# Two transformer layers: local attention, NF4 feed-forward, cross-attention, and mixture of experts

A Trainium2 kernel in Tile, and a series of changes to it. Each change is traced through the code, then its result is given.

The sixteen 128-row tiles `xs` stay in SBUF throughout, while TensorE works through three PSUM tags: `wide`, `turned` and `summed`. In the first phase `interleave` mixes the steps of banded attention `attn(n)` with NF4 quantisation of the feed-forward weights and then with `ffn(u)`, and `ab.close()` ends its pools. The second phase opens `wcd`, `route`, `wc`, `cp` and `rp` and runs `cross(u)`, `moe_in(u)` and, after every second `u`, `router`, which scatters token rows to the DRAM tile `xb`. The `ep` loop runs 32 experts on rows of `xb` and stores to `yb`, and the `op` loop gathers six rows per token and adds them with `gates`. The waits on tiles come from the recorded accesses to each tile, and a slot is handed on when all accessors of its tile have ended.

## The inputs

The reference program's inputs, by name, type and shape:

~~~text
x: float32 [16, 128, 512]
ctx_2048: float32 [16, 128, 512]
L0_xattn_w_in: float32 [384, 128]
L0_xattn_b_in: float32 [384]
L0_xattn_w_out: float32 [128, 128]
L0_xattn_b_out: float32 [128]
L0_xattn_w_ct: float32 [128, 128]
L0_xattn_b_ct: float32 [128]
L0_ffn_weight1: bfloat16 [1408, 512]
L0_ffn_weight2: bfloat16 [1408, 512]
L0_ffn_weight3: bfloat16 [512, 1408]
L1_xattn_wq: float32 [512, 512]
L1_xattn_bq: float32 [512]
L1_xattn_wkv: float32 [1024, 512]
L1_xattn_bkv: float32 [1024]
L1_xattn_wp: float32 [512, 512]
L1_xattn_bp: float32 [512]
L1_ffn_gate_w: float32 [32, 512]
L1_ffn_bias: float32 [32]
L1_ffn_w_gate: float32 [32, 256, 512]
L1_ffn_w_up: float32 [32, 256, 512]
L1_ffn_w_down: float32 [32, 512, 256]
L1_ffn_sg: float32 [256, 512]
L1_ffn_su: float32 [256, 512]
L1_ffn_sd: float32 [512, 256]
~~~

## The kernel

This version passes the check below.

~~~python
from contextlib import ExitStack
import numpy as np
import concourse.bacc as bacc
import concourse.bass as bass
import concourse.tile as tile
from concourse import mybir
from concourse._compat import with_exitstack
from concourse.bass_utils import run_bass_kernel_spmd
from concourse.masks import make_identity
F32 = mybir.dt.float32
BF16 = mybir.dt.bfloat16
I32 = mybir.dt.int32
AF = mybir.ActivationFunctionType
ALU = mybir.AluOpType
AX = mybir.AxisListType
PSUM = bass.MemoryType.PSUM
DRAM = bass.MemoryType.DRAM
P = 128
NB = 16
D = 512
FF = 1408
NFC = FF // P
NE = 32
TOPK = 6
CAP = 192
INTER = 256
NU = NB // 2
NEG = -3.0e38
MAGIC = 12582912.0
FAR = 1048576.0
NF4_ABOVE = (
    -0.84765625, -0.609375, -0.458984375, -0.33984375, -0.2353515625, -0.138671875, -0.045654296875,
    0.039794921875, 0.1201171875, 0.203125, 0.291015625, 0.388671875, 0.5, 0.640625, 0.859375,
)
NF4_STEP = (
    0.3046875, 0.171875, 0.12890625, 0.109375, 0.1005859375, 0.09326171875, 0.09130859375,
    0.07958984375, 0.08154296875, 0.0849609375, 0.091796875, 0.103515625, 0.12109375, 0.16015625,
    0.27734375,
)
def interleave(*gens):
    live = [[g, w, 0.0] for g, w in gens]
    while live:
        entry = min(live, key=lambda e: e[2])
        entry[2] += entry[1]
        if next(entry[0], StopIteration) is StopIteration:
            live.remove(entry)
def chain(*gens):
    for g in gens:
        yield from g
@with_exitstack
def kernel_body(ctx: ExitStack, tc: tile.TileContext, t: dict, out: bass.AP):
    nc = tc.nc
    V, S, G, T = nc.vector, nc.scalar, nc.gpsimd, nc.tensor
    const = ctx.enter_context(tc.tile_pool(name="const", bufs=1))
    xpool = ctx.enter_context(tc.tile_pool(name="xpool", bufs=1))
    dram = ctx.enter_context(tc.tile_pool(name="dram", bufs=1, space=DRAM))
    ps_s = ctx.enter_context(tc.tile_pool(name="ps_s", bufs=2, space=PSUM))
    ps_t = ctx.enter_context(tc.tile_pool(name="ps_t", bufs=2, space=PSUM))
    ps_m = ctx.enter_context(tc.tile_pool(name="ps_m", bufs=2, space=PSUM))
    stat = ctx.enter_context(tc.tile_pool(name="stat", bufs=6))
    def wide():
        return ps_s.tile([P, 2, 512], F32, tag="wide", name="wide")
    def turned(dtype=F32):
        return ps_t.tile([P, 4, P], dtype, tag="turned", name="turned")
    def summed():
        return ps_m.tile([P, 512], F32, tag="summed", name="summed")
    ident = const.tile([P, P], F32, name="ident")
    make_identity(nc, ident)
    ident16 = const.tile([P, P], BF16, name="ident16")
    V.tensor_copy(ident16, ident)
    ones = const.tile([P, P], F32, name="ones")
    G.memset(ones, 1.0)
    before = const.tile([P, P], F32, name="before")
    G.memset(before, 1.0)
    G.affine_select(
        out=before, in_=before, compare_op=ALU.is_gt, fill=0.0, base=0, pattern=[[1, P]], channel_multiplier=-1
    )
    band = const.tile([P, 256], F32, name="band")
    G.memset(band, 0.0)
    G.affine_select(
        out=band, in_=band, compare_op=ALU.is_ge, fill=NEG, base=0, pattern=[[1, 256]], channel_multiplier=-1
    )
    G.affine_select(
        out=band, in_=band, compare_op=ALU.is_ge, fill=NEG, base=P, pattern=[[-1, 256]], channel_multiplier=1
    )
    minus_half = const.tile([P, 1], F32, name="minus_half")
    G.memset(minus_half, -0.5)
    xs = []
    for n in range(NB):
        xt = xpool.tile([P, D], F32, name=f"x{n}")
        nc.sync.dma_start(out=xt, in_=t["x"][n])
        xs.append(xt)
    def load(pool, name, shape, dtype=F32, view=None, queue=None):
        w = pool.tile(shape, dtype, name=f"{name}_sb")
        (queue or nc.scalar).dma_start(out=w, in_=view if view is not None else t[name])
        return w
    def layernorm(dst, src):
        st = stat.tile([P, 6], F32, name="bn_st")
        V.bn_stats(st, src)
        mv = stat.tile([P, 2], F32, name="bn_mv")
        V.bn_aggr(mv, st)
        ve = stat.tile([P, 1], F32, name="bn_ve")
        G.tensor_scalar(ve, mv[:, 1:2], 1e-5, None, ALU.add)
        rstd = stat.tile([P, 1], F32, name="bn_rstd")
        G.tensor_tensor(rstd, ve, minus_half, ALU.pow)
        V.tensor_scalar(dst, src, mv[:, 0:1], rstd, ALU.subtract, ALU.mult)
    def turn4(dst, src, copy):
        tp = turned()
        for c in range(4):
            T.transpose(tp[:, c, :], src[:, c * P : (c + 1) * P], ident)
        copy(dst, tp)
    def qdq(dst, src):
        am = stat.tile([P, 1], F32, name="q_am")
        V.tensor_reduce(am, src, AX.X, ALU.max, apply_absolute_value=True)
        s = stat.tile([P, 1], F32, name="q_s")
        V.tensor_scalar(s, am, 1.0 / 127.0, 1e-8, ALU.mult, ALU.max)
        rs = stat.tile([P, 1], F32, name="q_rs")
        V.reciprocal(rs, s)
        V.tensor_scalar(dst, src, rs, MAGIC, ALU.mult, ALU.add)
        V.tensor_scalar(dst, dst, -MAGIC, 127.0, ALU.add, ALU.min)
        V.tensor_scalar(dst, dst, -127.0, s, ALU.max, ALU.mult)
    def expert_weights(w):
        gate = w[:, : 2 * D].rearrange("p (c i) -> p c i", c=4)
        up = w[:, 2 * D : 4 * D].rearrange("p (c i) -> p c i", c=4)
        down = w[:, 4 * D :].rearrange("p (c i) -> p c i", c=2)
        return gate, up, down
    def silu_mul(dst, a, b, pool, name):
        th = pool.tile(list(a.shape), F32, name=name)
        S.activation(th, a, AF.Tanh, scale=0.5)
        V.scalar_tensor_tensor(th, th, 1.0, a, ALU.add, ALU.mult)
        V.scalar_tensor_tensor(dst, th, 0.5, b, ALU.mult, ALU.mult)
    def glu(dst, wg, wu, x, N, pool):
        ps = wide()
        for m, w in enumerate((wg, wu)):
            for i in range(2):
                for c in range(4):
                    T.matmul(
                        ps[:, m, i * N : (i + 1) * N], lhsT=w[:, c, i * P : (i + 1) * P], rhs=x[:, c, :],
                        start=(c == 0), stop=(c == 3),
                    )
        a, b = (ps[:, m, : 2 * N].rearrange("p (i n) -> p i n", i=2) for m in range(2))
        silu_mul(dst, a, b, pool, "glu_th")
    ab = ctx.enter_context(ExitStack())
    wab = ab.enter_context(tc.tile_pool(name="wab", bufs=1))
    act = ab.enter_context(tc.tile_pool(name="act", bufs=2))
    wqk = load(wab, "wqk", [P, 4, P])
    bqk = load(wab, "bqk", [P, 4])
    wv0 = load(wab, "wv0", [P, P])
    bv0 = load(wab, "bv0", [P, P])
    wo0 = load(wab, "wo0", [P, P])
    bo0 = load(wab, "bo0", [P, 1])
    wct = load(wab, "wct", [P, P])
    bct = load(wab, "bct", [P, 1])
    w1t = wab.tile([P, 4, FF], F32, name="w1t")
    w2t = wab.tile([P, 4, FF], F32, name="w2t")
    w3t = wab.tile([P, NFC, D], F32, name="w3t")
    def attn(n):
        xt = xs[n]
        enc = act.tile([P, D], F32, name="enc")
        nc.sync.dma_start(out=enc, in_=t["ctx"][n])
        xn = act.tile([P, D], F32, name="xn")
        layernorm(xn, xt)
        qk = act.tile([P, 4, D], F32, name="qk")
        for m in range(4):
            pq = summed()
            T.matmul(pq, lhsT=wqk[:, m, :], rhs=xn, start=True, stop=True)
            if m % 2 == 0:
                S.activation(qk[:, m, :], pq, AF.Identity, bias=bqk[:, m : m + 1])
            else:
                V.tensor_scalar(qk[:, m, :], pq, bqk[:, m : m + 1], None, ALU.add)
        va = act.tile([P, 5, 8, 17], F32, name="va")
        G.memset(va[:, :, :, 16:17], 1.0)
        pv = wide()
        for b in range(5):
            lo, hi = max(0, 128 * b - 64), min(D, 128 * b + 64)
            T.matmul(
                pv[: hi - lo, b // 4, (b % 4) * P : (b % 4 + 1) * P],
                lhsT=xn[:, lo:hi], rhs=wv0, start=True, stop=True,
            )
        heads = bv0.rearrange("p (h i) -> p h i", i=16)
        V.tensor_tensor(
            va[:64, 0, :, :16], pv[:64, 0, :P].rearrange("p (h i) -> p h i", i=16), heads[:64], ALU.add
        )
        V.tensor_tensor(
            va[:, 1:4, :, :16], pv[:, 0, P:].rearrange("p (b h i) -> p b h i", b=3, i=16),
            heads.unsqueeze(1).to_broadcast([P, 3, 8, 16]), ALU.add,
        )
        V.tensor_tensor(
            va[:64, 4, :, :16], pv[:64, 1, :P].rearrange("p (h i) -> p h i", i=16), heads[:64], ALU.add
        )
        yield
        ot = act.tile([P, D], F32, name="ot")
        for i in range(4):
            k0, k1 = max(0, 128 * i - 64), min(D, 128 * i + 192)
            W = k1 - k0
            m0 = 64 if i == 0 else 0
            parts = [(0, 64), (64, 192)] if i == 0 else [(0, 128), (128, W)]
            po = summed()
            for u in range(2):
                sc = wide()
                for jj in range(2):
                    j = 2 * u + jj
                    rows = slice(32 * j, 32 * j + 32)
                    for hg in range(2):
                        T.matmul(
                            sc[:, jj, hg * 256 : hg * 256 + W],
                            lhsT=qk[rows, hg, i * P : (i + 1) * P], rhs=qk[rows, 2 + hg, k0:k1],
                            start=True, stop=True,
                        )
                pr = act.tile([P, 4, 256], F32, name="pr", bufs=3)
                V.scalar_tensor_tensor(
                    pr[:, :, :W], sc.rearrange("p a (b w) -> p (a b) w", w=256)[:, :, :W], 0.25,
                    band[:, m0 : m0 + W].unsqueeze(1).to_broadcast([P, 4, W]), ALU.mult, ALU.add,
                )
                mx = stat.tile([P, 4], F32, name="mx")
                V.tensor_reduce(mx, pr[:, :, :W], AX.X, ALU.max)
                G.tensor_tensor(
                    pr[:, :, :W], pr[:, :, :W], mx.unsqueeze(2).to_broadcast([P, 4, W]), ALU.subtract
                )
                S.activation(pr[:, :, :W], pr[:, :, :W], AF.Exp)
                pts = []
                for c, (c0, c1) in enumerate(parts):
                    K = c1 - c0
                    tp = turned()
                    for a in range(4):
                        T.transpose(tp[:K, a, :], pr[:, a, c0:c1], ident)
                    pt = act.tile([P, 4, P], F32, name="pt", bufs=4)
                    S.copy(pt[:K], tp[:K])
                    pts.append((pt, K))
                for a in range(4):
                    h = 4 * (a % 2) + 2 * u + a // 2
                    for c, (pt, K) in enumerate(pts):
                        T.matmul(
                            po[:, h * 17 : h * 17 + 17], lhsT=pt[:K, a, :], rhs=va[:K, i + c, h, :],
                            start=(c == 0), stop=(c == 1),
                        )
            pov = po[:, : 8 * 17].rearrange("p (h i) -> p h i", i=17)
            rd = stat.tile([P, 8, 1], F32, name="rd")
            V.reciprocal(rd, pov[:, :, 16:17])
            o = act.tile([P, 8, 16], F32, name="o")
            V.tensor_tensor(o, pov[:, :, :16], rd.to_broadcast([P, 8, 16]), ALU.mult)
            tp = turned()
            T.transpose(tp[:, 0, :], o.rearrange("p h i -> p (h i)"), ident)
            V.tensor_copy(ot[:, i * P : (i + 1) * P], tp[:, 0, :])
            yield
        p1 = summed()
        T.matmul(p1, lhsT=wo0, rhs=ot, start=True, stop=True)
        y = act.tile([P, D], F32, name="y")
        S.activation(y, p1, AF.Relu, bias=bo0)
        G.tensor_tensor(y, y, enc, ALU.mult)
        p2 = summed()
        T.matmul(p2, lhsT=wct, rhs=y, start=True, stop=True)
        V.scalar_tensor_tensor(xt, p2, bct, xt, ALU.add, ALU.add)
        yield
    def nf4(pool, name, rows, cols, dst):
        nr, nk = rows // P, cols // 64
        blocks = nr * nk
        src = t[name]
        w = pool.tile([P, nr, cols], BF16, tag="nf4_w", name="nf4_w")
        nc.scalar.dma_start(out=w, in_=src.rearrange("(r p) c -> p r c", p=P))
        wb = w.rearrange("p r (k i) -> p (r k) i", i=64)
        s1 = pool.tile([P, blocks], BF16, name="nf4_s1")
        V.tensor_reduce(s1, wb, AX.X, ALU.max, apply_absolute_value=True)
        yield
        flat = dram.tile([rows * nk], BF16, name=f"{name}_s1")
        as_rows = flat.rearrange("(r p k) -> p r k", p=P, k=nk)
        nc.sync.dma_start(out=as_rows, in_=s1.rearrange("p (r k) -> p r k", k=nk))
        NS = rows * nk // P
        sb = pool.tile([NS, 2, 64], BF16, name="nf4_sb")
        nc.sync.dma_start(out=sb, in_=flat.rearrange("(p a s) -> p a s", a=2, s=64))
        part = stat.tile([P, 1], F32, name="nf4_part")
        V.tensor_reduce(part, s1, AX.X, ALU.add)
        pm = summed()
        T.matmul(pm[:, 0:1], lhsT=ones, rhs=part, start=True, stop=True)
        mean = stat.tile([P, 1], BF16, name="nf4_mean")
        V.tensor_scalar(mean, pm[:, 0:1], 1.0 / (rows * nk), None, ALU.mult)
        r1 = pool.tile([P, blocks], F32, name="nf4_r1")
        V.reciprocal(r1, s1)
        V.tensor_tensor(wb, wb, r1.unsqueeze(2).to_broadcast([P, blocks, 64]), ALU.mult)
        yield
        cen = pool.tile([NS, 2, 64], BF16, name="nf4_cen")
        V.tensor_scalar(cen, sb, mean[:NS], None, ALU.subtract)
        am = stat.tile([NS, 2], F32, name="nf4_am")
        V.tensor_reduce(am, cen, AX.X, ALU.max, apply_absolute_value=True)
        V.reciprocal(am, am)
        qf = stat.tile([NS, 2], BF16, name="nf4_qf")
        V.tensor_scalar(qf, am, 128.0, None, ALU.mult)
        rqf = stat.tile([NS, 2], F32, name="nf4_rqf")
        V.reciprocal(rqf, qf)
        V.tensor_tensor(cen, cen, qf.unsqueeze(2).to_broadcast([NS, 2, 64]), ALU.mult)
        q = pool.tile([NS, 2, 64], F32, name="nf4_q")
        V.tensor_scalar(q, cen, MAGIC, -MAGIC, ALU.add, ALU.add)
        V.tensor_scalar(q, q, -128.0, 127.0, ALU.max, ALU.min)
        V.tensor_tensor(cen, q, rqf.unsqueeze(2).to_broadcast([NS, 2, 64]), ALU.mult)
        V.tensor_scalar(cen, cen, mean[:NS], None, ALU.add)
        back = dram.tile([rows * nk], BF16, name=f"{name}_back")
        nc.sync.dma_start(out=back.rearrange("(p a s) -> p a s", a=2, s=64), in_=cen)
        deq = pool.tile([P, blocks], BF16, name="nf4_deq")
        nc.sync.dma_start(
            out=deq.rearrange("p (r k) -> p r k", k=nk), in_=back.rearrange("(r p k) -> p r k", p=P, k=nk)
        )
        yield
        level = pool.tile([P, nr, cols], BF16, tag="nf4_level", name="nf4_level")
        step = pool.tile([P, nr, cols], BF16, tag="nf4_step", name="nf4_step")
        V.tensor_scalar(level, w, NF4_ABOVE[0], NF4_STEP[0], ALU.is_gt, ALU.mult)
        V.tensor_scalar(level, level, -1.0, None, ALU.add)
        for j in range(1, 15):
            V.tensor_scalar(step, w, NF4_ABOVE[j], NF4_STEP[j], ALU.is_gt, ALU.mult)
            V.tensor_tensor(level, level, step, ALU.add)
            yield
        lb = level.rearrange("p r (k i) -> p (r k) i", i=64)
        V.tensor_tensor(lb, lb, deq.unsqueeze(2).to_broadcast([P, blocks, 64]), ALU.mult)
        yield
        if nr == 4:
            for c in range(cols // P):
                tp = turned(BF16)
                for r in range(4):
                    T.transpose(tp[:, r, :], level[:, r, c * P : (c + 1) * P], ident16)
                S.copy(dst[:, c, :].rearrange("p (r f) -> p r f", r=4), tp)
                yield
        else:
            for r in range(nr):
                tp = turned(BF16)
                for c in range(4):
                    T.transpose(tp[:, c, :], level[:, r, c * P : (c + 1) * P], ident16)
                S.copy(dst[:, :, r * P : (r + 1) * P], tp)
                yield
    with tc.tile_pool(name="nf4", bufs=1) as pool:
        interleave(
            (chain(
                nf4(pool, "w1", FF, D, w1t), nf4(pool, "w2", FF, D, w2t), nf4(pool, "w3", D, FF, w3t)
            ), 1.0),
            (chain(*(attn(n) for n in range(6))), 2.0),
        )
    ffp = ab.enter_context(tc.tile_pool(name="ffp", bufs=2, reuse_waits="tile"))
    def ffn(u):
        xt2 = ffp.tile([P, 4, 2 * P], F32, name="f_xt")
        for nn in range(2):
            xn = ffp.tile([P, D], F32, name="f_xn")
            layernorm(xn, xs[2 * u + nn])
            turn4(xt2[:, :, nn * P : (nn + 1) * P], xn, V.tensor_copy)
        yield
        h = ffp.tile([P, NFC, 2 * P], F32, name="f_h", bufs=1)
        for f in range(NFC):
            ab2 = wide()
            for m, w in enumerate((w1t, w2t)):
                for c in range(4):
                    T.matmul(
                        ab2[:, m, : 2 * P], lhsT=w[:, c, f * P : (f + 1) * P], rhs=xt2[:, c, :],
                        start=(c == 0), stop=(c == 3),
                    )
            silu_mul(h[:, f, :], ab2[:, 0, : 2 * P], ab2[:, 1, : 2 * P], ffp, "f_th")
            yield
        for nn in range(2):
            po = summed()
            for f in range(NFC):
                T.matmul(
                    po, lhsT=h[:, f, nn * P : (nn + 1) * P], rhs=w3t[:, f, :],
                    start=(f == 0), stop=(f == NFC - 1),
                )
            xt = xs[2 * u + nn]
            V.tensor_tensor(xt, xt, po, ALU.add)
            yield
    interleave(
        (chain(*(attn(n) for n in range(6, NB))), 1.6),
        (chain(*(ffn(u) for u in range(NU))), 1.0),
    )
    ab.close()
    cd = ctx.enter_context(ExitStack())
    wcd = cd.enter_context(tc.tile_pool(name="wcd", bufs=1, reuse_waits="tile"))
    route = cd.enter_context(tc.tile_pool(name="route", bufs=1, reuse_waits="tile"))
    ahead = wcd.tile([P, 6 * D], F32, name="ahead")
    nc.sync.dma_start(out=ahead, in_=t["experts"][0])
    xb = dram.tile([NE * CAP, D], F32, name="xb")
    yb = dram.tile([NE * CAP, D], F32, name="yb")
    slots = route.tile([P, NB, TOPK], I32, name="slots")
    gates = route.tile([P, NB, TOPK], F32, name="gates")
    with ExitStack() as cx:
        wc = cx.enter_context(tc.tile_pool(name="wc", bufs=1, reuse_waits="tile"))
        cp = cx.enter_context(tc.tile_pool(name="cp", bufs=2, reuse_waits="tile"))
        rp = cx.enter_context(tc.tile_pool(name="rp", bufs=1, reuse_waits="tile"))
        wk1 = load(wc, "wk1", [P, 4, D])
        wv1 = load(wc, "wv1", [P, 4, D])
        bq1 = load(wc, "bq1", [P, 4])
        bk1 = load(wc, "bk1", [P, 4])
        bv1 = load(wc, "bv1", [P, D])
        bp1 = load(wc, "bp1", [P, D])
        gw = load(wc, "gw", [P, 4, NE])
        gb = load(wc, "gb", [P, NE])
        shared = load(wc, "shared", [P, 6 * D])
        wq1 = wc.tile([P, 4, D], F32, name="wq1t")
        wp1 = wc.tile([P, 4, D], F32, name="wp1t")
        zero = wc.tile([P, D], F32, name="zero")
        G.memset(zero, 0.0)
        rows = NE * CAP // P
        nc.sync.dma_start(
            out=xb.rearrange("(p r) d -> p r d", r=rows), in_=zero.unsqueeze(1).to_broadcast([P, rows, D])
        )
        first = wc.tile([P, NE], F32, name="first")
        G.iota(first, pattern=[[CAP, NE]], base=-int(FAR), channel_multiplier=0, allow_small_or_imprecise_dtypes=True)
        kth = wc.tile([P, TOPK, NE], F32, name="kth")
        G.iota(kth, pattern=[[1, TOPK], [0, NE]], base=1, channel_multiplier=0, allow_small_or_imprecise_dtypes=True)
        taken = wc.tile([P, NE], F32, name="taken")
        G.memset(taken, 0.0)
        for name, dst in (("wq1", wq1), ("wp1", wp1)):
            for oc in range(4):
                w = cp.tile([P, D], F32, name="w_q", tag="c_ctx")
                nc.scalar.dma_start(out=w, in_=t[name][oc * P : (oc + 1) * P])
                qdq(w, w)
                turn4(dst[:, :, oc * P : (oc + 1) * P], w, S.copy)
        def cross(u):
            ct = cp.tile([P, 4, 2 * P], F32, name="c_ct")
            xt2 = cp.tile([P, 4, 2 * P], F32, name="c_xt")
            for nn in range(2):
                c1 = cp.tile([P, D], F32, name="c_ctx", tag="c_ctx")
                nc.sync.dma_start(out=c1, in_=t["ctx"][2 * u + nn])
                turn4(ct[:, :, nn * P : (nn + 1) * P], c1, S.copy)
                xn = cp.tile([P, D], F32, name="c_xn")
                layernorm(xn, xs[2 * u + nn])
                qdq(xn, xn)
                turn4(xt2[:, :, nn * P : (nn + 1) * P], xn, V.tensor_copy)
            yield
            kt = cp.tile([P, 4, 2 * P], F32, name="c_kt")
            qt = cp.tile([P, 4, 2 * P], F32, name="c_qt")
            for dst, w, b, x in ((kt, wk1, bk1, ct), (qt, wq1, bq1, xt2)):
                for oc in range(4):
                    pm = summed()
                    for c in range(4):
                        T.matmul(
                            pm[:, : 2 * P], lhsT=w[:, c, oc * P : (oc + 1) * P], rhs=x[:, c, :],
                            start=(c == 0), stop=(c == 3),
                        )
                    S.activation(dst[:, oc, :], pm[:, : 2 * P], AF.Identity, bias=b[:, oc : oc + 1])
                yield
            for nn in range(2):
                n = 2 * u + nn
                cols = slice(nn * P, (nn + 1) * P)
                pm = summed()
                for c in range(4):
                    T.matmul(pm, lhsT=ct[:, c, cols], rhs=wv1[:, c, :], start=(c == 0), stop=(c == 3))
                va = cp.tile([P, 16, 33], F32, name="c_va")
                G.memset(va[:, :, 32:33], 1.0)
                V.tensor_tensor(
                    va[:, :, :32], pm.rearrange("p (h i) -> p h i", i=32),
                    bv1.rearrange("p (h i) -> p h i", i=32), ALU.add,
                )
                o = cp.tile([P, D], F32, name="c_o")
                oh = o.rearrange("p (c j i) -> p j c i", c=4, i=32)
                for m in range(2):
                    sc = wide()
                    for jj in range(2):
                        r = slice(64 * m + 32 * jj, 64 * m + 32 * jj + 32)
                        for c in range(4):
                            T.matmul(
                                sc[:, jj, c * P : (c + 1) * P], lhsT=qt[r, c, cols], rhs=kt[r, c, cols],
                                start=True, stop=True,
                            )
                    sv = sc.rearrange("p a (b w) -> p (a b) w", w=P)
                    mx = stat.tile([P, 8], F32, name="c_mx")
                    V.tensor_reduce(mx, sv, AX.X, ALU.max)
                    pr = cp.tile([P, 8, P], F32, name="c_pr")
                    V.tensor_tensor(pr, sv, mx.unsqueeze(2).to_broadcast([P, 8, P]), ALU.subtract)
                    S.activation(pr, pr, AF.Exp, scale=1.0 / float(np.sqrt(32.0)))
                    po = summed()
                    for half in range(2):
                        tp = turned()
                        for a in range(4):
                            T.transpose(tp[:, a, :], pr[:, 4 * half + a, :], ident)
                        pt = cp.tile([P, 4, P], F32, name="c_pt", bufs=3)
                        S.copy(pt, tp)
                        for a in range(4):
                            k = 4 * half + a
                            T.matmul(
                                po[:, k * 33 : k * 33 + 33], lhsT=pt[:, a, :], rhs=va[:, 4 * a + 2 * m + half, :],
                                start=True, stop=True,
                            )
                    pov = po[:, : 8 * 33].rearrange("p (j c i) -> p j c i", j=2, i=33)
                    rd = stat.tile([P, 2, 4, 1], F32, name="c_rd")
                    V.reciprocal(rd, pov[:, :, :, 32:33])
                    V.tensor_tensor(
                        oh[:, 2 * m : 2 * m + 2], pov[:, :, :, :32], rd.to_broadcast([P, 2, 4, 32]), ALU.mult
                    )
                    yield
                qdq(o, o)
                ot = cp.tile([P, 4, P], F32, name="c_ot")
                turn4(ot, o, V.tensor_copy)
                pm = summed()
                for c in range(4):
                    T.matmul(pm, lhsT=ot[:, c, :], rhs=wp1[:, c, :], start=(c == 0), stop=(c == 3))
                xt = xs[n]
                G.tensor_tensor(xt, xt, bp1, ALU.add)
                V.tensor_tensor(xt, xt, pm, ALU.add)
                yield
        sg, su, sd = expert_weights(shared)
        def router(g, logits, hns):
            sh = [P, 4, NE]
            def new(name):
                return rp.tile(sh, F32, name=name)
            e, v, ln, m, sco = new("r_e"), new("r_v"), new("r_ln"), new("r_m"), new("r_sco")
            V.scalar_tensor_tensor(e, logits, -1.0, logits, ALU.mult, ALU.min)
            S.activation(e, e, AF.Exp)
            V.tensor_scalar(v, e, 1.0, None, ALU.add)
            S.activation(ln, v, AF.Ln)
            V.tensor_scalar(v, v, -1.0, None, ALU.add)
            V.tensor_scalar(m, v, 0.0, None, ALU.is_equal)
            V.tensor_tensor(v, v, m, ALU.add)
            V.reciprocal(v, v)
            V.tensor_tensor(ln, ln, v, ALU.mult)
            V.tensor_tensor(ln, ln, m, ALU.add)
            V.tensor_tensor(ln, ln, e, ALU.mult)
            V.scalar_tensor_tensor(sco, logits, 0.0, ln, ALU.max, ALU.add)
            S.activation(sco, sco, AF.Sqrt)
            yield
            bia = new("r_bia")
            V.tensor_tensor(bia, sco, gb.unsqueeze(1).to_broadcast(sh), ALU.add)
            top = rp.tile([P, 4, 8], F32, name="r_top")
            for q in range(4):
                V.max(top[:, q, :], bia[:, q, :])
            least = top[:, :, TOPK - 1 : TOPK].to_broadcast(sh)
            sel, eq = new("r_sel"), new("r_eq")
            V.tensor_tensor(sel, bia, least, ALU.is_gt)
            V.tensor_tensor(eq, bia, least, ALU.is_equal)
            def running(src, a, b):
                for d in (1, 2, 4, 8, 16):
                    dst = a if src is not a else b
                    V.tensor_copy(dst[:, :, :d], src[:, :, :d])
                    V.tensor_tensor(dst[:, :, d:], src[:, :, d:], src[:, :, : NE - d], ALU.add)
                    src = dst
                return src
            room = rp.tile([P, 4], F32, name="r_room")
            V.tensor_reduce(room, sel, AX.X, ALU.add)
            V.tensor_scalar(room, room, -1.0, float(TOPK), ALU.mult, ALU.add)
            ra, rb = new("r_ra"), new("r_rb")
            cum = running(eq, ra, rb)
            V.tensor_tensor(m, cum, room.unsqueeze(2).to_broadcast(sh), ALU.is_le)
            V.tensor_tensor(m, m, eq, ALU.mult)
            V.tensor_tensor(sel, sel, m, ALU.add)
            yield
            w = new("r_w")
            V.tensor_tensor(w, sco, sel, ALU.mult)
            ws = rp.tile([P, 4], F32, name="r_ws")
            V.tensor_reduce(ws, w, AX.X, ALU.add)
            V.reciprocal(ws, ws)
            V.tensor_scalar(ws, ws, 1.5, None, ALU.mult)
            V.tensor_tensor(w, w, ws.unsqueeze(2).to_broadcast(sh), ALU.mult)
            pc = summed()
            flat = sel.rearrange("p q e -> p (q e)")
            T.matmul(pc[:, :P], lhsT=before, rhs=flat, start=True, stop=True)
            T.matmul(pc[:, P : 2 * P], lhsT=ones, rhs=flat, start=True, stop=True)
            pos = new("r_pos")
            for q in range(4):
                V.tensor_tensor(pos[:, q, :], taken, pc[:, q * NE : (q + 1) * NE], ALU.add)
                V.tensor_tensor(taken, taken, pc[:, P + q * NE : P + (q + 1) * NE], ALU.add)
            V.tensor_scalar(m, pos, float(CAP), None, ALU.is_lt)
            V.tensor_tensor(sel, sel, m, ALU.mult)
            V.tensor_tensor(pos, pos, first.unsqueeze(1).to_broadcast(sh), ALU.add)
            yield
            cum = running(sel, ra, rb)
            V.tensor_tensor(cum, cum, sel, ALU.mult)
            wide4 = [P, 4, TOPK, NE]
            pick = rp.tile(wide4, F32, name="r_pick")
            V.tensor_tensor(
                pick, cum.unsqueeze(2).to_broadcast(wide4), kth.unsqueeze(1).to_broadcast(wide4), ALU.is_equal
            )
            got = rp.tile(wide4, F32, name="r_got")
            sf = rp.tile([P, 4, TOPK], F32, name="r_sf")
            V.tensor_tensor(got, pick, pos.unsqueeze(2).to_broadcast(wide4), ALU.mult)
            V.tensor_reduce(sf, got, AX.X, ALU.add)
            V.tensor_scalar(slots[:, 4 * g : 4 * g + 4, :], sf, FAR, None, ALU.add)
            V.tensor_tensor(got, pick, w.unsqueeze(2).to_broadcast(wide4), ALU.mult)
            V.tensor_reduce(gates[:, 4 * g : 4 * g + 4, :], got, AX.X, ALU.add)
            for q in range(4):
                for k in range(TOPK):
                    G.indirect_dma_start(
                        out=xb[:, :],
                        out_offset=bass.IndirectOffsetOnAxis(ap=slots[:, 4 * g + q, k : k + 1], axis=0),
                        in_=hns[q], in_offset=None, bounds_check=NE * CAP - 1, oob_is_err=False,
                    )
            yield
        state = {}
        def moe_in(u):
            if u % 2 == 0:
                state["logits"] = cp.tile([P, 4, NE], F32, name="m_logits")
                state["hns"] = []
            logits, hns = state["logits"], state["hns"]
            ht = cp.tile([P, 4, 2 * P], F32, name="m_ht", bufs=1)
            for nn in range(2):
                hn = cp.tile([P, D], F32, name="m_hn", bufs=5)
                layernorm(hn, xs[2 * u + nn])
                turn4(ht[:, :, nn * P : (nn + 1) * P], hn, S.copy)
                pm = summed()
                for c in range(4):
                    T.matmul(
                        pm[:, :NE], lhsT=ht[:, c, nn * P : (nn + 1) * P], rhs=gw[:, c, :],
                        start=(c == 0), stop=(c == 3),
                    )
                V.tensor_copy(logits[:, len(hns), :], pm[:, :NE])
                hns.append(hn)
            yield
            si = cp.tile([P, 2, 2 * P], F32, name="m_si")
            glu(si, sg, su, ht, 2 * P, cp)
            V.tensor_scalar(si, si, -10.0, 10.0, ALU.max, ALU.min)
            yield
            for nn in range(2):
                pm = summed()
                for c in range(2):
                    T.matmul(
                        pm, lhsT=si[:, c, nn * P : (nn + 1) * P], rhs=sd[:, c, :], start=(c == 0), stop=(c == 1)
                    )
                xt = xs[2 * u + nn]
                V.tensor_tensor(xt, xt, pm, ALU.add)
            yield
            if u % 2 == 1:
                yield from router(u // 2, logits, hns)
        for u in range(NU + 1):
            both = [(cross(u), 1.0)] if u < NU else []
            if u:
                both.append((moe_in(u - 1), 2.0))
            interleave(*both)
    with tc.tile_pool(name="ep", bufs=2, reuse_waits="tile") as ep:
        for e2 in range(NE // 2):
            rows = slice(2 * e2 * CAP, (2 * e2 + 2) * CAP)
            xe = ep.tile([P, 3, D], F32, name="e_x")
            nc.sync.dma_start(out=xe, in_=xb[rows].rearrange("(r p) d -> p r d", p=P))
            xt = ep.tile([P, 4, 2 * CAP], F32, name="e_xt")
            for r in range(3):
                turn4(xt[:, :, r * P : (r + 1) * P], xe[:, r, :], S.copy if r % 2 else V.tensor_copy)
            for a in range(2):
                e = 2 * e2 + a
                w = ahead
                if e:
                    w = ep.tile([P, 6 * D], F32, name="e_w", bufs=3)
                    nc.sync.dma_start(out=w, in_=t["experts"][e])
                wg, wu, wd = expert_weights(w)
                h = ep.tile([P, 2, CAP], F32, name="e_h")
                glu(h, wg, wu, xt[:, :, a * CAP : (a + 1) * CAP], CAP, ep)
                for s0, s1 in ((0, P), (P, CAP)):
                    pm = summed()
                    for c in range(2):
                        T.matmul(pm[: s1 - s0], lhsT=h[:, c, s0:s1], rhs=wd[:, c, :], start=(c == 0), stop=(c == 1))
                    y = ep.tile([P, D], F32, name="e_y", bufs=4)
                    (S.copy if s0 else V.tensor_copy)(y[: s1 - s0], pm[: s1 - s0])
                    nc.sync.dma_start(out=yb[e * CAP + s0 : e * CAP + s1], in_=y[: s1 - s0])
    with tc.tile_pool(name="op", bufs=1, reuse_waits="tile") as op:
        bufs = []
        for b in range(4):
            got = op.tile([P, TOPK, D], F32, name=f"o_got{b}")
            (V if b % 2 else G).memset(got, 0.0)
            bufs.append(got)
        for n in range(NB):
            got, xt = bufs[n % 4], xs[n]
            for k in range(TOPK):
                G.indirect_dma_start(
                    out=got[:, k, :], out_offset=None, in_=yb[:, :],
                    in_offset=bass.IndirectOffsetOnAxis(ap=slots[:, n, k : k + 1], axis=0),
                    bounds_check=NE * CAP - 1, oob_is_err=False,
                )
            for k in range(TOPK):
                V.scalar_tensor_tensor(xt, got[:, k, :], gates[:, n, k : k + 1], xt, ALU.mult, ALU.add)
            nc.sync.dma_start(out=out[n], in_=xt)
def chunks(w):
    return w.reshape(-1, P, w.shape[1]).transpose(1, 0, 2)
def packed(gate, up, down):
    parts = [
        w.transpose(0, 2, 1).reshape(len(w), -1, P, w.shape[1]).transpose(0, 2, 1, 3).reshape(len(w), P, -1)
        for w in (gate, up, down)
    ]
    return np.concatenate(parts, axis=2)
def kernel(**inputs):
    i = {k: np.asarray(v) for k, v in inputs.items()}
    w_in, b_in = i["L0_xattn_w_in"], i["L0_xattn_b_in"]
    wqk = np.zeros((4, 4, 32, P), w_in.dtype)
    wqk[:, :, :16] = w_in[: 2 * P].reshape(4, 4, 16, P)
    bqk = np.zeros((4, 4, 32), b_in.dtype)
    bqk[:, :, :16] = b_in[: 2 * P].reshape(4, 4, 16)
    arrays = {
        "x": i["x"],
        "ctx": i["ctx_2048"],
        "wqk": wqk.reshape(4, P, P).transpose(2, 0, 1),
        "bqk": bqk.reshape(4, P).T,
        "wv0": w_in[2 * P :].T,
        "bv0": np.broadcast_to(b_in[2 * P :], (P, P)),
        "wo0": i["L0_xattn_w_out"].T,
        "bo0": i["L0_xattn_b_out"].reshape(P, 1),
        "wct": i["L0_xattn_w_ct"],
        "bct": i["L0_xattn_b_ct"].reshape(P, 1),
        "w1": i["L0_ffn_weight1"],
        "w2": i["L0_ffn_weight2"],
        "w3": i["L0_ffn_weight3"],
        "wq1": i["L1_xattn_wq"],
        "wp1": i["L1_xattn_wp"],
        "wk1": chunks(i["L1_xattn_wkv"][:D].T),
        "wv1": chunks(i["L1_xattn_wkv"][D:].T),
        "bq1": i["L1_xattn_bq"].reshape(4, P).T,
        "bk1": i["L1_xattn_bkv"][:D].reshape(4, P).T,
        "bv1": np.broadcast_to(i["L1_xattn_bkv"][D:], (P, D)),
        "bp1": np.broadcast_to(i["L1_xattn_bp"], (P, D)),
        "gw": chunks(i["L1_ffn_gate_w"].T),
        "gb": np.broadcast_to(i["L1_ffn_bias"], (P, NE)),
        "shared": packed(i["L1_ffn_sg"][None], i["L1_ffn_su"][None], i["L1_ffn_sd"][None])[0],
        "experts": packed(i["L1_ffn_w_gate"], i["L1_ffn_w_up"], i["L1_ffn_w_down"]),
    }
    arrays = {f"{k}_dram": np.ascontiguousarray(v) for k, v in arrays.items()}
    nc = bacc.Bacc("TRN2", target_bir_lowering=False, num_devices=1)
    t = {
        k[: -len("_dram")]: nc.dram_tensor(k, a.shape, mybir.dt.from_np(a.dtype), kind="ExternalInput").ap()
        for k, a in arrays.items()
    }
    out = nc.dram_tensor("out_dram", (NB, P, D), F32, kind="ExternalOutput").ap()
    with tile.TileContext(nc) as tc:
        kernel_body(tc, t, out)
    r = run_bass_kernel_spmd(nc, [arrays], core_ids=[0])
    return r.results[0]["out_dram"]
~~~

## The check

Each version is built for the chip and then run in the instruction-level simulator with its race detector on. The run must end, and the outputs must be finite and agree with the reference within bounds. A version can fail by a data race (a PSUM bank conflict among them), a semaphore race, a deadlock, NaN or inf, wrong values, a read of memory that it has not written, or a refusal by the build. The simulator fills memory that was never written with NaN and refuses most reads of bytes that still belong to an earlier tile. Tile gives a tile its slot at its first write; tiles of one tag take their slots in the order in which the code first writes them, while other ready work may be reordered; a deadlock over slots is found when the kernel is built.

## Change 1, to the kernel above

~~~diff
--- before.py
+++ after.py
@@ -332,7 +332,7 @@
             ), 1.0),
             (chain(*(attn(n) for n in range(6))), 2.0),
         )
-    ffp = ab.enter_context(tc.tile_pool(name="ffp", bufs=2, reuse_waits="tile"))
+    ffp = ab.enter_context(tc.tile_pool(name="ffp", bufs=2))
     def ffn(u):
         xt2 = ffp.tile([P, 4, 2 * P], F32, name="f_xt")
         for nn in range(2):
@@ -367,8 +367,8 @@
     )
     ab.close()
     cd = ctx.enter_context(ExitStack())
-    wcd = cd.enter_context(tc.tile_pool(name="wcd", bufs=1, reuse_waits="tile"))
-    route = cd.enter_context(tc.tile_pool(name="route", bufs=1, reuse_waits="tile"))
+    wcd = cd.enter_context(tc.tile_pool(name="wcd", bufs=1))
+    route = cd.enter_context(tc.tile_pool(name="route", bufs=1))
     ahead = wcd.tile([P, 6 * D], F32, name="ahead")
     nc.sync.dma_start(out=ahead, in_=t["experts"][0])
     xb = dram.tile([NE * CAP, D], F32, name="xb")
@@ -376,9 +376,9 @@
     slots = route.tile([P, NB, TOPK], I32, name="slots")
     gates = route.tile([P, NB, TOPK], F32, name="gates")
     with ExitStack() as cx:
-        wc = cx.enter_context(tc.tile_pool(name="wc", bufs=1, reuse_waits="tile"))
-        cp = cx.enter_context(tc.tile_pool(name="cp", bufs=2, reuse_waits="tile"))
-        rp = cx.enter_context(tc.tile_pool(name="rp", bufs=1, reuse_waits="tile"))
+        wc = cx.enter_context(tc.tile_pool(name="wc", bufs=1))
+        cp = cx.enter_context(tc.tile_pool(name="cp", bufs=2))
+        rp = cx.enter_context(tc.tile_pool(name="rp", bufs=1))
         wk1 = load(wc, "wk1", [P, 4, D])
         wv1 = load(wc, "wv1", [P, 4, D])
         bq1 = load(wc, "bq1", [P, 4])
@@ -612,12 +612,8 @@
             yield
             if u % 2 == 1:
                 yield from router(u // 2, logits, hns)
-        for u in range(NU + 1):
-            both = [(cross(u), 1.0)] if u < NU else []
-            if u:
-                both.append((moe_in(u - 1), 2.0))
-            interleave(*both)
-    with tc.tile_pool(name="ep", bufs=2, reuse_waits="tile") as ep:
+        interleave((chain(*(chain(cross(u), moe_in(u)) for u in range(NU))), 1.0))
+    with tc.tile_pool(name="ep", bufs=2) as ep:
         for e2 in range(NE // 2):
             rows = slice(2 * e2 * CAP, (2 * e2 + 2) * CAP)
             xe = ep.tile([P, 3, D], F32, name="e_x")
@@ -641,7 +637,7 @@
                     y = ep.tile([P, D], F32, name="e_y", bufs=4)
                     (S.copy if s0 else V.tensor_copy)(y[: s1 - s0], pm[: s1 - s0])
                     nc.sync.dma_start(out=yb[e * CAP + s0 : e * CAP + s1], in_=y[: s1 - s0])
-    with tc.tile_pool(name="op", bufs=1, reuse_waits="tile") as op:
+    with tc.tile_pool(name="op", bufs=1) as op:
         bufs = []
         for b in range(4):
             got = op.tile([P, TOPK, D], F32, name=f"o_got{b}")
~~~

The change drops `reuse_waits="tile"` from the pools that had it and runs `cross(u)` then `moe_in(u)` in sequence, in place of interleaving `cross(u)` with `moe_in(u - 1)`. Two things are to be checked: whether tiles of the later pools are written only after all accesses to the closed pools' bytes have ended, and whether every `m_hn` and `m_logits` slot is released before its next holder needs it.

`interleave` runs its generators until `live` is empty. Every `nf4` step is therefore traced before `ffp` opens, all `attn` and `ffn` steps before `ab.close()`, and all `cross`, `moe_in` and `router` steps before `ep`. A tile's release depends on all its accessors, and a later write to its bytes, such as `nc.sync.dma_start(out=ahead, in_=t["experts"][0])`, waits for that release. Each such wait points back to work traced earlier, so the later pools are written only after the old accesses and no circle forms.

`moe_in` writes two `m_hn` tiles per `u`. Each odd `u` ends with `router(u // 2, logits, hns)`, whose 24 `G.indirect_dma_start` calls read the group's four tiles. With five slots, the sixth tile, in `moe_in(2)`, is the first to need an old slot, and `router(0)` stands before it.

`m_logits` has two slots and one tile per group. The third tile, in `moe_in(4)`, follows the first one's last read in `router(0)`, `V.scalar_tensor_tensor(sco, logits, 0.0, ln, ALU.max, ALU.add)`. Every slot is released by earlier work.

Verdict: it passes the check.

Result: the version passed the check.

## Change 2, on top of change 1

~~~diff
--- before.py
+++ after.py
@@ -458,7 +458,7 @@
                     sv = sc.rearrange("p a (b w) -> p (a b) w", w=P)
                     mx = stat.tile([P, 8], F32, name="c_mx")
                     V.tensor_reduce(mx, sv, AX.X, ALU.max)
-                    pr = cp.tile([P, 8, P], F32, name="c_pr")
+                    pr = cp.tile([P, 8, P], F32, name="c_pr", bufs=3)
                     V.tensor_tensor(pr, sv, mx.unsqueeze(2).to_broadcast([P, 8, P]), ALU.subtract)
                     S.activation(pr, pr, AF.Exp, scale=1.0 / float(np.sqrt(32.0)))
                     po = summed()
@@ -509,7 +509,9 @@
             V.tensor_tensor(ln, ln, m, ALU.add)
             V.tensor_tensor(ln, ln, e, ALU.mult)
             V.scalar_tensor_tensor(sco, logits, 0.0, ln, ALU.max, ALU.add)
-            S.activation(sco, sco, AF.Sqrt)
+            half = new("r_half")
+            G.memset(half, 0.5)
+            G.tensor_tensor(sco, sco, half, ALU.pow)
             yield
             bia = new("r_bia")
             V.tensor_tensor(bia, sco, gb.unsqueeze(1).to_broadcast(sh), ALU.add)
~~~

The change gives `c_pr` three buffers and replaces the `AF.Sqrt` activation on `sco` with a GpSimd power by a tile `r_half` set to 0.5. Two things are to be checked: whether the power on `sco` yields the square root for every value the router produces, and whether `wc`, `cp`, `rp` and the pools still open fit together in a partition of SBUF.

`e` is the exponential of `min(-logits, logits)`, so it lies between 0 and 1. Adding `m` keeps `v` from zero before `V.reciprocal(v, v)`, and `ln` ends as a nonnegative factor times `e`. `sco` is `max(logits, 0)` plus that, never negative, and `G.memset(half, 0.5)` precedes the power. The power is the square root for every value.

The Trainium skill, on the page "SBUF — State Buffer", leaves about 208 KiB usable in a partition, 212,992 bytes. With tiles rounded up to 32 bytes, `const` takes 2,848, `xpool` 32,768, `stat` 3,072, `wcd` 12,288, `route` 768 and `wc` 52,928, together 104,672.

`cp` held 91,264 bytes in the version it starts from, and a third `c_pr` of `[P, 8, P]` adds 4,096, making 95,360. That leaves at most 12,960 bytes. `rp` has thirteen tiles of 512 bytes with `r_half`, `r_pick` and `r_got` at 3,072 each, and 288 bytes of small tiles: 13,088. It is at least 128 bytes too large, so `rp` cannot be placed.

Verdict: the build refuses it.

Result: the version was refused by the build.

~~~text
ValueError: Not enough space for pool "rp" with 12.78125 kb per partition, max_allocated=0 in MemoryType.SB. There was 12.5 kb per partition left
  Pool allocated at kernel.py:381
  line 709, in kernel: kernel_body(tc, t, out)
~~~

## Change 3, to the kernel above

~~~diff
--- before.py
+++ after.py
@@ -612,12 +612,8 @@
             yield
             if u % 2 == 1:
                 yield from router(u // 2, logits, hns)
-        for u in range(NU + 1):
-            both = [(cross(u), 1.0)] if u < NU else []
-            if u:
-                both.append((moe_in(u - 1), 2.0))
-            interleave(*both)
-    with tc.tile_pool(name="ep", bufs=2, reuse_waits="tile") as ep:
+        interleave((chain(*(chain(cross(u), moe_in(u)) for u in range(NU))), 1.0))
+    with tc.tile_pool(name="ep", bufs=2) as ep:
         for e2 in range(NE // 2):
             rows = slice(2 * e2 * CAP, (2 * e2 + 2) * CAP)
             xe = ep.tile([P, 3, D], F32, name="e_x")
~~~

The change runs `cross(u)` and `moe_in(u)` one after the other for each `u`, in place of interleaving neighbours, and drops `reuse_waits="tile"` from `ep`. Two things are to be checked: whether each write to `ep` waits for the last accesses to the bytes of `wc`, `cp` and `rp`, and whether the new order leaves `m_hn` and `m_logits` slots free when their next tiles are written.

The first write of `ep` in code order is the load of `xe` from `xb[rows]`. It reads what the four `router` calls scatter, so it follows all 96 `G.indirect_dma_start` calls that write `xb`. The `e_w` loads read only `t["experts"][e]`; what orders them is the bytes they take over. All accesses to `wc`, `cp` and `rp` are traced inside `with ExitStack() as cx`, each tile's release depends on all its accessors, and a write into its bytes waits for that release. Every write to `ep` is thus behind the old accesses.

In the new order `cross(u)` finishes updating `xs[2 * u]` and `xs[2 * u + 1]` before `moe_in(u)` reads them. Tiles one to four of `m_hn` come from `moe_in(0)` and `moe_in(1)`, and `router(0)` then scatters all four. `moe_in(2)` puts tile five in the fifth slot and tile six in the first, already read.

`m_logits` needs an old slot first in `moe_in(4)`, after `router(0)` has read that slot's tile. Both tags find their slots free.

Verdict: it passes the check.

Result: the version passed the check.

## Change 4, to the kernel above

~~~diff
--- before.py
+++ after.py
@@ -583,9 +583,9 @@
                 state["logits"] = cp.tile([P, 4, NE], F32, name="m_logits")
                 state["hns"] = []
             logits, hns = state["logits"], state["hns"]
-            ht = cp.tile([P, 4, 2 * P], F32, name="m_ht", bufs=1)
+            ht = cp.tile([P, 4, 2 * P], F32, name="m_ht")
             for nn in range(2):
-                hn = cp.tile([P, D], F32, name="m_hn", bufs=5)
+                hn = cp.tile([P, D], F32, name="m_hn", bufs=6)
                 layernorm(hn, xs[2 * u + nn])
                 turn4(ht[:, :, nn * P : (nn + 1) * P], hn, S.copy)
                 pm = summed()
~~~

The change gives `m_ht` the pool's default of two buffers and raises `m_hn` from five buffers to six. Two things are to be checked: whether `cp` with these buffers fits in a partition of SBUF beside `wc`, `rp` and the pools still open, and whether each `m_hn` slot is rewritten only after the router's scatter has read the tile it held.

Before `cp` opens, `const`, `xpool`, `stat`, `wcd`, `route` and `wc` hold 2,848, 32,768, 3,072, 12,288, 768 and 52,928 bytes of a partition, together 104,672. In `cp` the tags with two slots take 24,576 (six of 2,048), 40,960 (five of 4,096), 4,224 (`c_va`) and 1,024 (`m_logits`). `c_pt` takes 6,144, `m_ht` now 8,192 and `m_hn` now 12,288, which makes 97,408.

The Trainium skill, on the page "SBUF — State Buffer", gives about 208 KiB usable, 212,992 bytes, so at most 10,912 remain. `rp` needs twelve tiles of 512 bytes, `r_pick` and `r_got` at 3,072 each, and 288 bytes for `r_top`, `r_sf`, `r_room` and `r_ws`: 12,576. It is at least 1,664 bytes short.

For `m_hn`, six slots hold the four tiles of `moe_in(0)` and `moe_in(1)` and the two of `moe_in(2)`. The seventh tile, in `moe_in(3)`, takes the first slot, whose scatters stand in `router(0)` at the end of `moe_in(1)`. The slots are sound, but `rp` has no room.

Verdict: the build refuses it.

Result: the version was refused by the build.

~~~text
ValueError: Not enough space for pool "rp" with 12.28125 kb per partition, max_allocated=0 in MemoryType.SB. There was 10.5 kb per partition left
  Pool allocated at kernel.py:381
  line 711, in kernel: kernel_body(tc, t, out)
~~~

## Change 5, on top of change 1

~~~diff
--- before.py
+++ after.py
@@ -369,8 +369,7 @@
     cd = ctx.enter_context(ExitStack())
     wcd = cd.enter_context(tc.tile_pool(name="wcd", bufs=1))
     route = cd.enter_context(tc.tile_pool(name="route", bufs=1))
-    ahead = wcd.tile([P, 6 * D], F32, name="ahead")
-    nc.sync.dma_start(out=ahead, in_=t["experts"][0])
+    wex = cd.enter_context(tc.tile_pool(name="wex", bufs=2))
     xb = dram.tile([NE * CAP, D], F32, name="xb")
     yb = dram.tile([NE * CAP, D], F32, name="yb")
     slots = route.tile([P, NB, TOPK], I32, name="slots")
@@ -404,7 +403,7 @@
         G.memset(taken, 0.0)
         for name, dst in (("wq1", wq1), ("wp1", wp1)):
             for oc in range(4):
-                w = cp.tile([P, D], F32, name="w_q", tag="c_ctx")
+                w = cp.tile([P, D], F32, name="w_q", tag="w_q")
                 nc.scalar.dma_start(out=w, in_=t[name][oc * P : (oc + 1) * P])
                 qdq(w, w)
                 turn4(dst[:, :, oc * P : (oc + 1) * P], w, S.copy)
@@ -412,7 +411,7 @@
             ct = cp.tile([P, 4, 2 * P], F32, name="c_ct")
             xt2 = cp.tile([P, 4, 2 * P], F32, name="c_xt")
             for nn in range(2):
-                c1 = cp.tile([P, D], F32, name="c_ctx", tag="c_ctx")
+                c1 = cp.tile([P, D], F32, name="c_ctx")
                 nc.sync.dma_start(out=c1, in_=t["ctx"][2 * u + nn])
                 turn4(ct[:, :, nn * P : (nn + 1) * P], c1, S.copy)
                 xn = cp.tile([P, D], F32, name="c_xn")
@@ -458,7 +457,7 @@
                     sv = sc.rearrange("p a (b w) -> p (a b) w", w=P)
                     mx = stat.tile([P, 8], F32, name="c_mx")
                     V.tensor_reduce(mx, sv, AX.X, ALU.max)
-                    pr = cp.tile([P, 8, P], F32, name="c_pr")
+                    pr = cp.tile([P, 8, P], F32, name="c_pr", bufs=3)
                     V.tensor_tensor(pr, sv, mx.unsqueeze(2).to_broadcast([P, 8, P]), ALU.subtract)
                     S.activation(pr, pr, AF.Exp, scale=1.0 / float(np.sqrt(32.0)))
                     po = summed()
@@ -509,7 +508,9 @@
             V.tensor_tensor(ln, ln, m, ALU.add)
             V.tensor_tensor(ln, ln, e, ALU.mult)
             V.scalar_tensor_tensor(sco, logits, 0.0, ln, ALU.max, ALU.add)
-            S.activation(sco, sco, AF.Sqrt)
+            half = new("r_half")
+            G.memset(half, 0.5)
+            G.tensor_tensor(sco, sco, half, ALU.pow)
             yield
             bia = new("r_bia")
             V.tensor_tensor(bia, sco, gb.unsqueeze(1).to_broadcast(sh), ALU.add)
@@ -583,9 +584,9 @@
                 state["logits"] = cp.tile([P, 4, NE], F32, name="m_logits")
                 state["hns"] = []
             logits, hns = state["logits"], state["hns"]
-            ht = cp.tile([P, 4, 2 * P], F32, name="m_ht", bufs=1)
+            ht = cp.tile([P, 4, 2 * P], F32, name="m_ht")
             for nn in range(2):
-                hn = cp.tile([P, D], F32, name="m_hn", bufs=5)
+                hn = cp.tile([P, D], F32, name="m_hn", bufs=6)
                 layernorm(hn, xs[2 * u + nn])
                 turn4(ht[:, :, nn * P : (nn + 1) * P], hn, S.copy)
                 pm = summed()
@@ -623,10 +624,8 @@
                 turn4(xt[:, :, r * P : (r + 1) * P], xe[:, r, :], S.copy if r % 2 else V.tensor_copy)
             for a in range(2):
                 e = 2 * e2 + a
-                w = ahead
-                if e:
-                    w = ep.tile([P, 6 * D], F32, name="e_w", bufs=3)
-                    nc.sync.dma_start(out=w, in_=t["experts"][e])
+                w = wex.tile([P, 6 * D], F32, name="e_w")
+                nc.sync.dma_start(out=w, in_=t["experts"][e])
                 wg, wu, wd = expert_weights(w)
                 h = ep.tile([P, 2, CAP], F32, name="e_h")
                 glu(h, wg, wu, xt[:, :, a * CAP : (a + 1) * CAP], CAP, ep)
~~~

The change loads all expert weights through a two-buffer pool `wex` in place of `ahead` and `e_w` in `ep`, separates the `w_q` and `c_ctx` tags, adds buffers to `c_pr`, `m_ht` and `m_hn`, and computes the router's square root on GpSimd. Two things are to be checked: whether each `e_w` load waits for its slot's last matmul, and whether all pools open together fit in SBUF.

`wex` gives `e_w` two slots, so the load for expert `e + 2` takes the slot of expert `e`. The last reads of that tile are the four matmuls with `rhs=wd[:, c, :]`, traced before the later load, and its release depends on them. Each load waits for its slot's last matmul, and no wait points forward.

`wcd` now holds no tile, and `wex` holds two of `[P, 6 * D]`, 24,576 bytes. With `const` at 2,848, `xpool` 32,768, `stat` 3,072, `route` 768 and `wc` 52,928, the pools opened before `cp` take 116,960 bytes of the about 208 KiB usable. That leaves at most 96,032.

`cp` held 91,264 in the version it starts from. The separate `w_q` tag adds two tiles of 2,048 bytes, a third `c_pr` adds 4,096, a second `m_ht` adds 4,096 and a sixth `m_hn` adds 2,048. The sum is 105,600, which is at least 9,568 over. `rp`, now 13,088 bytes, would find no room either, but `cp` is opened first and is where placement stops.

Verdict: the build refuses it.

Result: the version was refused by the build.

~~~text
ValueError: Not enough space for pool "cp" with 103.125 kb per partition, max_allocated=0 in MemoryType.SB. There was 93.625 kb per partition left
  Pool allocated at kernel.py:379
  line 706, in kernel: kernel_body(tc, t, out)
~~~

## Change 6, to the kernel above

~~~diff
--- before.py
+++ after.py
@@ -367,8 +367,8 @@
     )
     ab.close()
     cd = ctx.enter_context(ExitStack())
-    wcd = cd.enter_context(tc.tile_pool(name="wcd", bufs=1, reuse_waits="tile"))
-    route = cd.enter_context(tc.tile_pool(name="route", bufs=1, reuse_waits="tile"))
+    wcd = cd.enter_context(tc.tile_pool(name="wcd", bufs=1))
+    route = cd.enter_context(tc.tile_pool(name="route", bufs=1))
     ahead = wcd.tile([P, 6 * D], F32, name="ahead")
     nc.sync.dma_start(out=ahead, in_=t["experts"][0])
     xb = dram.tile([NE * CAP, D], F32, name="xb")
@@ -509,7 +509,9 @@
             V.tensor_tensor(ln, ln, m, ALU.add)
             V.tensor_tensor(ln, ln, e, ALU.mult)
             V.scalar_tensor_tensor(sco, logits, 0.0, ln, ALU.max, ALU.add)
-            S.activation(sco, sco, AF.Sqrt)
+            half = new("r_half")
+            G.memset(half, 0.5)
+            G.tensor_tensor(sco, sco, half, ALU.pow)
             yield
             bia = new("r_bia")
             V.tensor_tensor(bia, sco, gb.unsqueeze(1).to_broadcast(sh), ALU.add)
~~~

The change drops `reuse_waits="tile"` from `wcd` and `route` and computes the router's square root as a GpSimd power of `sco` by `r_half`. Two things are to be checked: whether writes to `ahead`, `slots` and `gates` wait for all accesses to the bytes of the pools closed by `ab.close()`, and whether `rp` with `r_half` fits in SBUF beside the other open pools.

`ahead` is written by `nc.sync.dma_start(out=ahead, in_=t["experts"][0])`, which reads only an input, so the bytes it takes over are what order it. `slots` and `gates` are written by VectorE in `router`. The bytes belonged to pools closed by `ab.close()`, and both `interleave` calls, with every `attn`, `nf4` and `ffn` access, are traced before that line. A tile's release depends on all its accessors, and a pool opened without the argument still hands out bytes only after it. The three tiles' writes therefore follow the old accesses, and each wait points to earlier work.

`r_half` is `[P, 4, NE]`, 512 bytes, which takes `rp` from 12,576 to 13,088. `const`, `xpool`, `stat`, `wcd`, `route` and `wc` hold 104,672 bytes and `cp` 91,264. The total is 209,024, within the 212,992 bytes of 208 KiB.

`sco` is `max(logits, 0)` plus a nonnegative multiple of `e`, so its power by 0.5 is its square root, and `G.memset(half, 0.5)` writes the exponent first.

Verdict: it passes the check.

Result: the version passed the check.

## Change 7, on top of change 1

~~~diff
--- before.py
+++ after.py
@@ -509,7 +509,9 @@
             V.tensor_tensor(ln, ln, m, ALU.add)
             V.tensor_tensor(ln, ln, e, ALU.mult)
             V.scalar_tensor_tensor(sco, logits, 0.0, ln, ALU.max, ALU.add)
-            S.activation(sco, sco, AF.Sqrt)
+            half = new("r_half")
+            G.memset(half, 0.5)
+            G.tensor_tensor(sco, sco, half, ALU.pow)
             yield
             bia = new("r_bia")
             V.tensor_tensor(bia, sco, gb.unsqueeze(1).to_broadcast(sh), ALU.add)
@@ -583,9 +585,9 @@
                 state["logits"] = cp.tile([P, 4, NE], F32, name="m_logits")
                 state["hns"] = []
             logits, hns = state["logits"], state["hns"]
-            ht = cp.tile([P, 4, 2 * P], F32, name="m_ht", bufs=1)
+            ht = cp.tile([P, 4, 2 * P], F32, name="m_ht")
             for nn in range(2):
-                hn = cp.tile([P, D], F32, name="m_hn", bufs=5)
+                hn = cp.tile([P, D], F32, name="m_hn", bufs=6)
                 layernorm(hn, xs[2 * u + nn])
                 turn4(ht[:, :, nn * P : (nn + 1) * P], hn, S.copy)
                 pm = summed()
~~~

The change computes the router's square root as a GpSimd power of `sco` by a new tile `r_half`, gives `m_ht` two buffers and raises `m_hn` to six. Two things are to be checked: whether `cp` and `rp` with the added buffers fit in SBUF beside `wc` and the other open pools, and whether the power matches the square root closely enough to keep the router's selection.

`m_ht` is `[P, 4, 2 * P]`, 4,096 bytes, and a second slot adds that much to `cp`; a sixth `m_hn` adds 2,048. From 91,264 bytes in the version it starts from, `cp` grows to 97,408. `r_half` adds 512 bytes to the 12,576 of `rp`, making 13,088.

The pools opened earlier are `const` 2,848, `xpool` 32,768, `stat` 3,072, `wcd` 12,288, `route` 768 and `wc` 52,928, together 104,672. The Trainium skill, on the page "SBUF — State Buffer", gives about 208 KiB usable, 212,992 bytes. `cp` fits in the about 108,000 that remain and leaves at most 10,912. `rp`, opened next, needs at least 2,176 more than what is left.

In the router, `sco` is `max(logits, 0)` plus a nonnegative multiple of `e`, so its power by 0.5 is the square root. `least` is taken from the same `bia` that `sel` and `eq` compare with it, and `room` completes the six choices. Nothing fails there, but `rp` cannot be placed.

Verdict: the build refuses it.

Result: the version was refused by the build.

~~~text
ValueError: Not enough space for pool "rp" with 12.78125 kb per partition, max_allocated=0 in MemoryType.SB. There was 10.5 kb per partition left
  Pool allocated at kernel.py:381
  line 709, in kernel: kernel_body(tc, t, out)
~~~
